# A change to a kernel

A Trainium2 kernel in raw Bass. Each change is traced through the code before it is run; then its result is given, and at the end why.

## The inputs

The reference program's inputs, by name, type and shape:

~~~text
x: float32 [16, 256, 512]
ctx_2048: float32 [16, 256, 512]
mask_Bx1x2048_fk1: float32 [16, 1, 512]
L0_attn_w_q: float32 [512, 2048]
L0_attn_w_kv: float32 [512, 1024]
L0_attn_w_dense: float32 [2048, 512]
L0_xattn_Wq: float32 [256, 256]
L0_xattn_bq: float32 [256]
L0_xattn_Wk: float32 [256, 256]
L0_xattn_bk: float32 [256]
L0_xattn_Wv: float32 [256, 256]
L0_xattn_bv: float32 [256]
L0_ffn_Wg: float32 [8, 512]
L0_ffn_W1: float32 [8, 256, 512]
L0_ffn_W2: float32 [8, 512, 256]
L0_ffn_W3: float32 [8, 256, 512]
L0_ffn_bias: float32 [8]
~~~

## The kernel

This version passes the check below. Parts that the changes do not touch are left out, as marked.

~~~python
from contextlib import ExitStack
import concourse.bass as bass
from concourse import mybir
F32 = mybir.dt.float32
F32R = mybir.dt.float32r
BF16 = mybir.dt.bfloat16
I32 = mybir.dt.int32
ACT = mybir.ActivationFunctionType
ALU = mybir.AluOpType
AX = mybir.AxisListType
P = 128
BANK = 512
LN_EPS = 1e-5
def wait_alone(eng, sem, value, past):
    if not isinstance(value, int):
        value = eng.to_reg(value)
    eng.wait_ge(*past)
    eng.wait_ge(sem, value)
def attention_phase(nc, x_rows, w_q, w_kv, w_dense, x1_rows, TOKENS, HIDDEN, SEQ, HEADS, GROUPS):
# ... lines 20 to 23 left out
    NH = G * HPG
# ... lines 25 to 27 left out
    UNITS = 2 * NH
# ... lines 29 to 32 left out
    XT_STEPS = {UNITS - 2: (0, 2), UNITS - 1: (2, KT)}
    NEG = -1.0e30
    with ExitStack() as ctx:
# ... lines 36 to 74 left out
        consts = sem("consts")
# ... lines 76 to 110 left out
        def tokens(rows, pair):
            return rows[pair].rearrange("(n p) h -> p n h", p=P)
# ... lines 113 to 132 left out
        SPLIT_AT_TURN = ({6: 0, 7: 1, UNITS - 1: 2}, {7: 0, 8: 1})
# ... lines 134 to 145 left out
        with nc.Block() as block:
            @block.sync
            def _(sp):
                sp.sem_inc(stored, 16)
# ... lines 150 to 157 left out
                def body(t, kind, half):
# ... lines 159 to 168 left out
                    rows = x_rows if half == 0 else x1_rows
                    sp.dma_start(acc[:], tokens(rows, t - half * PAIRS)).then_inc(acc_loaded, 16)
# ... lines 171 to 178 left out
            def _(pool):
# ... lines 180 to 195 left out
                def body(t, kind, half):
                    for u in range(UNITS):
                        s = u % 2
                        wait_alone(pool, rinv_done, UNITS * t + u + 1, (consts, 6))
# ... lines 200 to 205 left out
            def _(act):
# ... lines 207 to 220 left out
                def probs_transposed(t, u):
                    act.wait_ge(pT_filled, UNITS * t + u + 1)
                    nc.scalar.activation(pT[0][:, u % 4, :], ps_pT[u % 2][:, 0:3 * P], ACT.Copy).then_inc(pT_high, 1)
                def exponentials(t, u):
                    s = u % 2
                    act.wait_ge(max_done, UNITS * t + u + 1)
# ... lines 227 to 250 left out
                def body(t, kind, half):
                    last = kind == "last"
                    for u in range(UNITS):
# ... lines 254 to 269 left out
                    probs_transposed(t, UNITS - 1)
# ... lines 271 to 285 left out
            def _(dve):
# ... lines 287 to 319 left out
                def maxima(t, u):
                    s = u % 2
                    dve.wait_ge(s_filled, UNITS * t + u + 1)
# ... lines 323 to 325 left out
                def normaliser(t, u):
                    s = u % 2
                    dve.wait_ge(exp_done, UNITS * t + u + 1)
                    nc.vector.reciprocal(rinv[:, s, :], rowsum[:, s, :]).then_inc(rinv_done, 1)
                    dve.wait_ge(rinv_done, UNITS * t + u + 1)
                    nc.vector.tensor_scalar(probs[:, s, 0:P], probs[:, s, 0:P], rinv[:, s, 0:1], None,
                                            ALU.mult).then_inc(probs_done_first, 1)
                def pT_low_part(t, u):
                    dve.wait_ge(pT_high, UNITS * t + u + 1)
# ... lines 335 to 344 left out
                dve.sem_inc(c_low, 1)
                dve.sem_inc(d_added, 1)
# ... lines 347 to 368 left out
                def body(t, kind, half):
                    last = kind == "last"
                    for u in range(UNITS):
# ... lines 372 to 395 left out
                        if UNITS - 4 <= u:
                            add_dense(t, 0, u - (UNITS - 4))
                    pT_low_part(t, UNITS - 1)
# ... lines 399 to 419 left out
            def _(pe):
                def product3(out, w, w_at, m, m_at, first=True, last=True):
                    for a, b, st, en in ((0, 0, first, False), (0, 1, False, False), (1, 0, False, last)):
# ... lines 423 to 478 left out
                def transposes(t, u):
                    s = u % 2
                    pe.wait_ge(probs_done_first, UNITS * t + u + 1)
                    pe.wait_ge(probs_done, UNITS * t + u + 1)
# ... lines 483 to 485 left out
                def values_product(t, n):
                    m, b = unit(2 * n)
                    g, s = m // HPG, 2 * n % 4
                    pe.wait_ge(pT_low, UNITS * t + 2 * n + 2)
# ... lines 490 to 521 left out
                def body(t, kind, half):
                    last = kind == "last"
                    for u in range(UNITS):
# ... lines 525 to 534 left out
                        if u == UNITS - 4:
                            pe.wait_ge(w_low, NCH * (half + 1))
                        if UNITS - 4 <= u:
                            dense(t, 0, u - (UNITS - 4))
                    transposes(t, UNITS - 1)
# ... lines 540 to 559 left out
def cross_attention_phase(nc, x1_seq, context_seq, mask, mask_cols, w_qT, b_q, w_kT, b_k, w_vT, b_v, aux_dram, rinv_dram, x2_seq):
    B, C, T = x1_seq.shape
    DH = 16
    HQ = 4
    QUADS = C // (DH * HQ)
    CT = C // P
    TBL = T // P
    SIDE = P // 2
    AUX, MASKROWS, AUXROWS = 3 * DH, 6, 8
    MAXROWS, EXPROWS = AUX + MASKROWS, AUX + AUXROWS
# ... lines 570 to 572 left out
    UNITS = 2 * TBL
# ... lines 574 to 576 left out
    assert T == BANK and DH == 16 and QUADS == 4 and CT == 2 and TBL == 4
    with ExitStack() as ctx:
# ... lines 579 to 584 left out
        stack = sb("stack", [P, QUADS, 2, 2, T], F32R)
        probs = sb("probs", [P, 2, 2, 2, T])
        v_stack = sb("v_stack", [P, TBL, C // DH, 32])
# ... lines 588 to 599 left out
        late = sb("late", [2 * DH, 4, 2, T], F32R)
# ... lines 601 to 603 left out
        mask_rows, one_minus, neg_row = (probs[0:B, 0, i // 2, i % 2, :] for i in range(3))
        max_rows = probs[0:B, 1].rearrange("b p i t -> b (p i) t").rearrange("b (r s) t -> b r s t", r=2)
# ... lines 606 to 613 left out
        nm_rows = sb("nm_rows", [2 * HQ, T])
# ... lines 615 to 619 left out
        r_b, x_res, y = (out_tiles[:, i, :, :] for i in range(3))
        aux = out_tiles[0:B].rearrange("b i q t -> b (i q t)").rearrange("b (r s t) -> b r s t", r=MASKROWS, s=2)
# ... lines 622 to 625 left out
        consts = sem("consts")
# ... lines 627 to 651 left out
        stacked = [sem(f"stacked{q}") for q in range(QUADS)]
# ... lines 653 to 659 left out
        e_filled = sem("e_filled")
# ... lines 661 to 669 left out
        y_done = sem("y_done")
        xres_clear = sem("xres_clear")
        xres_loaded = sem("xres_loaded")
        y_stored = sem("y_stored")
# ... lines 674 to 698 left out
            return at if where is None else FILLS * where[0] + PRO + at - (1 if kind(where) == "last" else 0)
        def tile_no(b, name):
            return 4 * b + TILES.index(name)
        def score_fills(last):
            order = []
            for q, k in TURNS:
                for p in range(2):
                    order.append(("E", q, k, p))
                    if not (last and q >= 2):
                        order.append(("M", q, k, p))
            return order
        SCORES = {"prologue": [("M", q, k, p) for q in (2, 3) for k in range(TBL) for p in range(2)],
                  "body": score_fills(False), "tail": score_fills(False), "last": score_fills(True)}
        TURN_ROUND = (0, len(SCORES["body"]) // 2)
        def slots(where):
            if where == "prologue":
                return [(i + 2) % 3 for i in range(len(SCORES[where]))]
            out = [1, 2]
            for i in range(len(SCORES[where])):
                out.append(out[-2] if i in TURN_ROUND else 3 - out[-1] - out[-2])
            return out[2:]
        SLOTS = {k: slots(k) for k in SCORES}
        assert SLOTS["prologue"][-2:] == [1, 2] and SLOTS["body"][-2:] == [1, 2]
        def slot_of(where, fill):
            return SLOTS[where][SCORES[where].index(fill)]
        def user_before(where, before, fill):
            i = SCORES[where].index(fill)
            mine = SLOTS[where][i]
            for j in range(i - 1, -1, -1):
                if SLOTS[where][j] == mine:
                    return 0, SCORES[where][j]
            if before is not None:
                for j in range(len(SCORES[before]) - 1, -1, -1):
                    if SLOTS[before][j] == mine:
                        return -1, SCORES[before][j]
            return None
        def e_no(b, q, k, p):
            return UNITS * (QUADS * b + q) + 2 * k + p
        def m_no(b, q, k, p):
            return UNITS * (QUADS * b + q + 2) + 2 * k + p
        def loop(eng, body):
            body(0, True, False, False)
            with eng.Fori(1, B - 2) as b:
                body(b, False, False, False)
            body(B - 2, False, True, False)
            body(B - 1, False, True, True)
        def static(b):
            return isinstance(b, int)
        def head_cols(t, p):
            return t.rearrange("c (q d p i) -> c p q i d", q=QUADS, d=DH, p=2, i=2)[:, p]
        with nc.Block() as block:
            @block.sync
            def _(sp):
                for n, t in enumerate((w_qT, w_kT, w_vT)):
                    sp.dma_start(w_stage[:, n, :, :], t.rearrange("(k p) o -> p k o", p=P)).then_inc(w_loaded, 16)
                sp.dma_start(bias_v[:], b_v.to_broadcast([P, C])).then_inc(w_loaded, 16)
                sp.dma_start(mask_rows, mask).then_inc(mrow_loaded, 16)
                def load_xc(b):
                    sp.dma_start(x_in[:], x1_seq[b].rearrange("(k p) t -> p k t", p=P)).then_inc(xc_loaded, 16)
                    sp.dma_start(c_in[:], context_seq[b].rearrange("(k p) t -> p k t", p=P)).then_inc(xc_loaded, 16)
                def load_mask_b(b):
                    sp.dma_start(mask_b[:], mask[b].rearrange("(o t) -> o t", o=1).to_broadcast([P, T])).then_inc(mask_b_loaded, 16)
                def load_mask_col(b):
                    sp.dma_start(mask_col[:], mask_cols[b]).then_inc(mask_col_loaded, 16)
                def load_mask_r(b):
                    sp.dma_start(mask_r[:], mask[b].rearrange("(o c t) -> o c t", o=1, c=32)
                                 .to_broadcast([HQ, 32, TC])).then_inc(mask_r_loaded, 16)
                def load_biases():
                    with nc.allow_non_contiguous_dma(reason="two small vectors"):
                        for n, src in (("q", b_q), ("k", b_k)):
                            heads = src.rearrange("(u d p i) h -> h u i d p", u=2, d=DH, p=2, i=2)
                            for q in range(QUADS):
                                for i in range(2):
                                    r = 2 * DH * q + DH * i
                                    sp.dma_start(bias[n][r:r + DH, :], heads[q // 2, q % 2, i]).then_inc(w_loaded, 16)
                def stack_half(b, q, i):
                    base = 2 * DH * q if q < QUADS - 1 else 0
                    of = tile if q < QUADS - 1 else late
                    src = slice(base + DH * i, base + DH * (i + 1))
                    for n, (query, key) in enumerate(PAIRS):
# ... lines 779 to 787 stand in the diff
                    if not (static(b) and b == 0):
                        wait_alone(sp, stacked[QUADS - 1], STACKS * b, (consts, 4))
                    sp.dma_start(late[:].bitcast(F32), tile[P - 2 * DH:P].bitcast(F32)).then_inc(late_copied, 16)
                def stack_negmax(b, q):
                    wait_alone(sp, nm_rows_done, QUADS * b + q + 1, (consts, 4))
                    for i in range(2):
                        r = SIDE * i + MAXROWS
                        sp.dma_start(stack[r:r + 2, q, 0, :, :].bitcast(F32),
                                     nm_rows[HQ * i:HQ * (i + 1), :]).then_inc(nm_stacked, 16)
                def sums_out(g, q):
                    wait_alone(sp, o_out, g + 1, (consts, 4))
                    if not (static(g) and g == 0):
                        wait_alone(sp, r_done, g, (consts, 4))
                    sp.dma_start(sums[:], o_sb[DH::32, q, :]).then_inc(sums_loaded, 16)
                def reciprocals_out(g, q):
                    wait_alone(sp, r_done, g + 1, (consts, 4))
                    sp.dma_start(rinv_dram[q].rearrange("(p c) -> p c", p=P), r_out[:]).then_inc(r_stored, 16)
                def reciprocals_in(g, q):
# ... lines 806 to 819 stand in the diff
                load_mask_r(0)
                load_biases()
                sp.wait_ge(aux_step, AUX_STEPS)
                for p in range(2):
                    sp.dma_start(aux_dram[:, 0:MASKROWS, :, p, :], aux).then_inc(aux_stored, 16)
                    sp.dma_start(aux_dram[:, MASKROWS:AUXROWS, :, p, :], max_rows).then_inc(aux_stored, 16)
                sp.wait_ge(aux_stored, 64)
                sp.wait_ge(xs_low, 1)
                sp.wait_ge(cs_low, 1)
                load_xc(1)
                sp.wait_ge(tile_low, 4)
                stack_quad(0, 0)
                stack_quad(0, 1)
                load_mask_b(1)
# ... lines 834 to 845 stand in the diff
                        reciprocals_out(g - 2, 2)
                    stack_negmax(b, 1)
                    if not first:
                        sums_out(g - 1, 3)
                    stack_half(b, 3, 1)
                    if not first:
                        reciprocals_in(g - 2, 2)
                    if not tail:
                        wait_alone(sp, xs_low, b + 2, (consts, 4))
                        wait_alone(sp, cs_low, b + 2, (consts, 4))
                        load_xc(b + 2)
                    if not last:
                        wait_alone(sp, v_done, QUADS * (b + 1), (consts, 4))
                        load_mask_col(b + 1)
                    if not first:
# ... lines 861 to 870 stand in the diff
                        copy_late(b + 1)
                    if not first:
                        reciprocals_in(g - 1, 3)
                    if not tail:
# ... lines 875 to 880 stand in the diff
                    sums_out(g + 1, 1)
# ... lines 882 to 893 stand in the diff
                        stack_negmax(b + 1, 0)
                    sums_out(g + 2, 2)
                    if not last:
                        stack_half(b + 1, 2, 1)
                    reciprocals_in(g + 1, 1)
                loop(sp, body)
                sums_out(QUADS * B - 1, 3)
# ... lines 901 to 908 stand in the diff
                nc.gpsimd.memset(ident[:], 0.0).then_inc(consts, 1)
                nc.gpsimd.memset(minus_half[:], -0.5).then_inc(consts, 1)
                nc.gpsimd.memset(v_stack[:], 0.0).then_inc(consts, 1)
                pool.wait_ge(consts, 3)
                nc.gpsimd.affine_select(out=ident[:], in_=ident[:], compare_op=ALU.not_equal, fill=1.0, base=0,
                                        pattern=[[-1, P]], channel_multiplier=1).then_inc(consts, 1)
                nc.gpsimd.memset(v_stack[:, :, :, DH:DH + 1], 1.0).then_inc(consts, 1)
                def norm_scale(b):
                    wait_alone(pool, aggr_done, CT * (b + 1), (consts, 5))
                    nc.gpsimd.tensor_scalar(rstd[:], mv[:, :, 1], LN_EPS, None, ALU.add).then_inc(norm_step, 1)
                    pool.wait_ge(norm_step, 3 * b + 1)
                    nc.gpsimd.tensor_tensor(rstd[:], rstd[:], minus_half[:], ALU.pow).then_inc(norm_step, 1)
                    pool.wait_ge(norm_step, 3 * b + 2)
                    nc.gpsimd.tensor_tensor(shift[:], mv[:, :, 0], rstd[:], ALU.mult).then_inc(norm_step, 1)
                    wait_alone(pool, norm_step, 3 * b + 3, (consts, 5))
                    nc.gpsimd.tensor_scalar(shift[:], shift[:], -1.0, None, ALU.mult).then_inc(scale_done, 1)
                def low(dst, full, high, high_sem, n, out_sem):
                    pool.wait_ge(high_sem, n)
                    nc.gpsimd.tensor_tensor(dst, full, high.bitcast(F32), ALU.subtract).then_inc(out_sem, 1)
                def context_low(b):
                    low(cs[1][:], c_in[:], cs[0][:], cs_high, b + 1, cs_low)
                def x_low(b):
                    low(xs[1][:], xn[:], xs[0][:], xs_high, b + 1, xs_low)
                def tile_low_part(b, name):
                    n, p = name[0], int(name[1])
                    low(tile[:, SPLIT[n][1], p, :], raw[n][:, p, :], tile[:, SPLIT[n][0], p, :], tile_high, tile_no(b, name) + 1, tile_low)
                def values(b, q):
                    if q == 0:
                        wait_alone(pool, vbias_done, 2 * (b + 1), (consts, 5))
                        wait_alone(pool, mask_col_loaded, 16 * (b + 1), (consts, 5))
                    if not (static(b) and b == 0):
                        wait_alone(pool, o_filled, QUADS * (b - 1) + q + 1, (consts, 5))
                    for k in range(TBL):
                        ins = nc.gpsimd.tensor_scalar(
                            v_stack[:, k, HQ * q:HQ * q + HQ, 0:DH],
# ... lines 944 to 949 stand in the diff
                    if q == 0:
                        pool.wait_ge(xres_loaded, 16 * HQ * (b + 1))
                        if not (static(b) and b == 0):
                            pool.wait_ge(y_stored, 16 * HQ * b)
                    pool.wait_ge(o_scaled, g + 2)
                    nc.gpsimd.tensor_tensor(y[:, q, :], r_b[:, q, :], x_res[:, q, :], ALU.add).then_inc(y_done, 1)
                pool.wait_ge(consts, 5)
                pool.sem_inc(o_scaled, 1)
                norm_scale(0)
                context_low(0)
                x_low(0)
                for name in TILES:
# ... lines 962 to 967 stand in the diff
                context_low(1)
                x_low(1)
                def body(b, first, tail, last):
                    g = QUADS * b
                    values(b, 3)
                    if not last:
                        for name in TILES[:3]:
                            tile_low_part(b + 1, name)
                    if not first:
                        residual(b - 1, g - 2, 2)
                    if not last:
# ... lines 979 to 984 stand in the diff
                        values(b + 1, 0)
                        values(b + 1, 1)
                    if not tail:
                        context_low(b + 2)
                    residual(b, g, 0)
                    if not tail:
                        x_low(b + 2)
                    if not last:
                        values(b + 1, 2)
                    residual(b, g + 1, 1)
# ... lines 995 to 1000 stand in the diff
                for n, name in enumerate("qk"):
                    for k in range(CT):
                        for p in range(2):
                            ins = nc.scalar.activation(
                                w[name][0][:, k, p * P:(p + 1) * P].rearrange("c (q i d) -> c q i d", q=QUADS, i=2),
                                head_cols(w_stage[:, n, k, :], p), ACT.Copy)
                    ins.then_inc(w_high, 1)
                nc.scalar.activation(w["v"][0][:], w_stage[:, 2, :, :], ACT.Copy).then_inc(w_high, 1)
                def context_high(b):
                    act.wait_ge(xc_loaded, 32 * (b + 1))
                    if not (static(b) and b == 0):
                        act.wait_ge(vbias_done, 2 * b)
                    nc.scalar.activation(cs[0][:], c_in[:], ACT.Copy).then_inc(cs_high, 1)
                def normalised(b):
                    act.wait_ge(scale_done, b + 1)
                    if not (static(b) and b == 0):
                        act.wait_ge(xs_low, b)
                    for k in range(CT):
                        nc.scalar.activation(xn[:, k, :], x_in[:, k, :], ACT.Identity, bias=shift[:, k:k + 1],
                                             scale=rstd[:, k:k + 1]).then_inc(xn_done, 1)
                def x_high(b):
                    act.wait_ge(xn_done, CT * (b + 1))
                    nc.scalar.activation(xs[0][:], xn[:], ACT.Copy).then_inc(xs_high, 1)
                def tile_high_part(b, name):
                    n, p = name[0], int(name[1])
                    act.wait_ge(raw_done, tile_no(b, name) + 1)
                    if name == TILES[0] and not (static(b) and b == 0):
                        act.wait_ge(stacked[0], STACKS * b)
                        act.wait_ge(stacked[1], STACKS * b)
                        act.wait_ge(stacked[2], STACKS * b)
                        act.wait_ge(late_copied, 16 * b)
                    nc.scalar.activation(tile[:, SPLIT[n][0], p, :], raw[n][:, p, :], ACT.Copy).then_inc(tile_high, 1)
                def negmax_rows(where, b, q):
                    g = QUADS * b + q
                    ahead = 0 if where is None else (1 if q == 0 else 0)
                    act.wait_ge(proj_filled, fill_no(where, f"m{q}", ahead) + 1)
                    if not (static(g) and g == 0):
                        act.wait_ge(nm_stacked, 32 * g)
                    nc.scalar.activation(nm_rows[:], ps_p[0:2 * HQ, :], ACT.Copy).then_inc(nm_rows_done, 1)
                def exps(where, b, q, k, p):
                    act.wait_ge(e_filled, e_no(b, q, k, p) + 1)
                    ps = ps_s[slot_of(kind(where), ("E", q, k, p))]
                    nc.scalar.activation(probs[:, k % 2, p, :, :], ps[:], ACT.Exp, scale=0.25).then_inc(e_done, 1)
                def output(g, q):
                    act.wait_ge(o_filled, g + 1)
                    if not (static(g) and g < QUADS):
                        act.wait_ge(o_scaled, g - QUADS + 2)
                    nc.scalar.activation(o_sb[:, q, :], ps_o[:], ACT.Copy).then_inc(o_out, 1)
                context_high(0)
                normalised(0)
                x_high(0)
                for name in TILES:
                    tile_high_part(0, name)
                context_high(1)
                normalised(1)
                x_high(1)
                negmax_rows(None, 0, 0)
                def body(b, first, tail, last):
                    g = QUADS * b
                    where = (b, "last" if last else "tail" if tail else "body")
                    for q, k in TURNS:
                        exps(where, b, q, k, 0)
                        if k == 0 and not (first and q == 0):
                            output(g + q - 1, (q - 1) % QUADS)
                        exps(where, b, q, k, 1)
                        if k == 0 and not (last and q == QUADS - 1):
                            negmax_rows(where, b + (q + 1) // QUADS, (q + 1) % QUADS)
                        if not last:
                            for name, at in (("k0", (0, 1)), ("k1", (0, 2)), ("q0", (0, 3)), ("q1", (1, 0))):
                                if at == (q, k):
                                    tile_high_part(b + 1, name)
                        if not tail:
                            if (q, k) == (2, 3):
                                context_high(b + 2)
                            if (q, k) == (3, 1):
                                normalised(b + 2)
                            if (q, k) == (3, 2):
                                x_high(b + 2)
                loop(act, body)
                output(QUADS * B - 1, 3)
            @block.vector
            def _(dve):
# ... lines 1083 to 1150 left out
                def split_maxima(g):
                    highs, lows = (nm_split[:, :, :, s, :].rearrange("t k i p -> t k p i") for s in range(2))
                    dve.wait_ge(m_reduced, UNITS * (g + 1))
# ... lines 1154 to 1178 left out
                def body(b, first, tail, last):
                    g = QUADS * b
                    where = (b, "last" if last else "tail" if tail else "body")
                    for q, k in TURNS:
# ... lines 1183 to 1195 left out
                        if k == TBL - 1 and not (first and q == 0):
                            masked_reciprocal(g + q - 1, b + (q - 1) // QUADS, (q - 1) % QUADS)
                loop(dve, body)
                masked_reciprocal(QUADS * B - 1, B - 1, 3)
            @block.tensor
            def _(pe):
# ... lines 1202 to 1240 left out
                def negmax_transpose(where, b, q):
                    pe.wait_ge(nm_low, QUADS * b + q + 1)
                    for k in range(TBL):
                        ins = nc.tensor.transpose(ps_p[0:2 * HQ, k * P:(k + 1) * P],
# ... lines 1245 to 1255 left out
                def max_scores(where, before, b, q, k, p):
                    quad = (q + 2) % QUADS
                    if k == 0 and p == 0:
                        pe.wait_ge(stacked[quad], STACKS * (b + (q + 2) // QUADS + 1))
                    ps = score_slot(where, before, b, ("M", q, k, p))
                    for i in range(2):
                        rows = slice(SIDE * i, SIDE * i + MAXROWS)
                        ins = nc.tensor.matmul(ps[:, i, :], stack[rows, quad, 0, p, k * P:(k + 1) * P],
                                               stack[rows, quad, 1, p, :], start=True, stop=True)
                    ins.then_inc(m_filled, 1)
                def exp_scores(where, before, b, q, k, p):
# ... lines 1267 to 1269 left out
                    for i in range(2):
                        rows = slice(SIDE * i, SIDE * i + EXPROWS)
                        ins = nc.tensor.matmul(ps[:, i, :], stack[rows, q, 1, p, k * P:(k + 1) * P],
                                               stack[rows, q, 0, p, :], start=True, stop=True)
                    ins.then_inc(e_filled, 1)
                def values_product(g, q, k):
                    pe.wait_ge(e_done, UNITS * g + 2 * k + 2)
# ... lines 1277 to 1279 left out
                    for h in range(HQ):
                        ins = nc.tensor.matmul(ps_o[32 * h:32 * h + 32, :], v_stack[:, k, HQ * q + h, :],
# ... lines 1282 to 1301 left out
                def body(b, first, tail, last):
                    g = QUADS * b
                    where = (b, "last" if last else "tail" if tail else "body")
                    here, before = kind(where), "prologue" if first else "body"
                    for q, k in TURNS:
                        for p in range(2):
# ... lines 1308 to 1310 left out
                            if p == 0:
# ... lines 1312 to 1315 left out
                                elif not first:
# ... lines 1317 to 1325 left out
                values_product(QUADS * B - 1, QUADS - 1, TBL - 1)
def in_steps(eng, steps, step, first=2, last=2):
    for n in range(first):
        step(n, n // 2, n % 2)
    end = steps - last
    with eng.Fori(first // 2, end // 2) as t:
# ... lines 1332 to 1341 left out
def experts_scratch(nc):
    E, T, H = 8, 4096, 512
    return [nc.dram_tensor("rows_by_expert", [E * (T + P) + P, H + 4], F32, kind="Internal").ap()]
def experts_phase(nc, out, w_gT, w_13T, w_2T, bias, rows):
    GT, H = BANK, out.shape[1]
    GROUPS = (out.shape[0] - P) // GT
    x2_rows = out[0:GROUPS * GT].rearrange("(g n) h -> g n h", n=GT)
    T = GROUPS * GT
# ... lines 1350 to 1360 left out
    with ExitStack() as ctx:
# ... lines 1362 to 1375 left out
        route_tokens(nc, x2_rows, out, w_gT, w_13T, w_2T, bias, rows, w13, w13_raw, [xT_high, xT_low], w2, ident, tile_expert, tile_expert_int,
                     tile_row_int, GROUPS, GT, TB, KT, FT, T, H, E, REGION, PAD_ROW, W0, W1, BEST, TOKEN, ROW, TILES, PASSES)
        run_experts(nc, rows, out, w13, w2, ident, tile_expert, tile_expert_int, tile_row_int,
                    KT, FT, FF, H, E, W0, W1, BEST, TOKEN, ROW, TILES, PASSES)
def route_tokens(nc, x2_rows, out, w_gT, w_13T, w_2T, bias, rows, w13, w13_raw, xT, w2, ident, tile_expert, tile_expert_int,
                 tile_row_int, GROUPS, GT, TB, KT, FT, T, H, E, REGION, PAD_ROW, W0, W1, BEST, TOKEN, ROW, TILES, PASSES):
    with ExitStack() as ctx:
# ... lines 1383 to 1440 left out
        consts = sem("consts")
# ... lines 1442 to 1474 left out
        with nc.Block() as block:
            @block.sync
            def _(sp):
# ... lines 1478 to 1484 left out
                sp.dma_start(rows[PAD_ROW:PAD_ROW + P], pad_rows[:]).then_inc(pad_tile_out, 16)
# ... lines 1486 to 1495 left out
            def _(pool):
# ... lines 1497 to 1521 left out
                def send(G, i, blocks):
                    wait_alone(pool, placed, G + 1, (consts, 11))
                    for n in blocks:
                        for k in range(2):
                            nc.gpsimd.indirect_dma_start(rows, bass.IndirectOffsetOnAxis(place_int[i][:, n, k:k + 1], 0),
                                                         xn[i][:, n, :], None).then_inc(scattered[i], 16)
                def group(G, t, i):
                    first, last = isinstance(G, int) and G == 0, isinstance(G, int) and G == GROUPS - 1
                    if not first:
# ... lines 1531 to 1533 left out
                    if not first:
# ... lines 1535 to 1543 left out
                for e in range(E):
                    nc.gpsimd.indirect_dma_start(rows, bass.IndirectOffsetOnAxis(pad_place[:, e:e + 1], 0),
# ... lines 1546 to 1709 left out
def run_experts(nc, rows, out, w13, w2, ident, tile_expert, tile_expert_int, tile_row_int,
                KT, FT, FF, H, E, W0, W1, BEST, TOKEN, ROW, TILES, PASSES):
    LAST_ROW = rows.shape[0] - P
    with ExitStack() as ctx:
# ... lines 1714 to 1747 left out
        which = sem("which")
        meta_done = sem("meta_done")
        place_done = sem("place_done")
        with nc.Block() as block:
            @block.sync
            def _(sp):
                def tile(u, t, i):
# ... lines 1755 to 1758 left out
                    sp.dma_start(row[i][:], rows[bass.ds(r, P), :]).then_inc(row_loaded[i], 16)
                in_steps(sp, TILES, tile, last=1)
            @block.gpsimd
            def _(pool):
# ... lines 1763 to 1771 left out
                in_steps(pool, TILES, tile, first=4, last=3)
# ... lines 1773 to 1793 left out
            def _(dve):
                S = 3
# ... lines 1796 to 1828 left out
                dve.sem_inc(y_copied, 1)
                low(0, 0)
                meta(0, 0, 0)
                in_steps(dve, TILES, tile, first=4, last=3)
                y_copy(TILES - 1, (TILES - 1) % 2)
            @block.tensor
            def _(pe):
# ... lines 1836 to 1856 left out
                def tile(u, t, i):
                    first = isinstance(u, int) and u == 0
                    e = expert_of(u)
                    e_before = None if first else expert_of(u - 1)
                    pe.wait_ge(x_low, u + 1)
                    m = 0
                    for j in range(KT):
                        for a, c in PASSES:
                            if m == 9 and not first:
# ... lines 1866 to 1873 left out
                    if not first:
# ... lines 1875 to 1879 left out
def decoder_layer(nc, x, context, mask, mask_cols, a_wq, a_wkv, a_wd, x_wq, x_bq, x_wk, x_bk, x_wv, x_bv,
                  f_wg, f_w13, f_w2, f_bias, out):
    B, S, H = x.shape
    GROUPS = 4
    HEADS = a_wq.shape[1] // P
    x1 = nc.dram_tensor("x1", [B, S, H], F32, kind="Internal").ap()
    x2 = out[0:B * S].rearrange("(b s) h -> b s h", s=S)
    aux = nc.dram_tensor("mask_rows_split", [B, 8, 2, 2, H], F32, kind="Internal").ap()
# ... lines 1888 to 1890 left out
    attention_phase(nc, by_512(x), a_wq, a_wkv, a_wd, by_512(x1), B * S, H, S, HEADS, GROUPS)
    cross_attention_phase(nc, x1, context, mask, mask_cols, x_wq, x_bq, x_wk, x_bk, x_wv, x_bv, aux, rinv, x2)
    experts_phase(nc, out, f_wg, f_w13, f_w2, f_bias, *experts_scratch(nc))
def kernel(**inputs):
# ... lines 1895 to 1898 left out
    B, S, H = a["x"].shape
    C = a["L0_xattn_Wq"].shape[0]
    mask = a["mask_Bx1x2048_fk1"].reshape(B, H)
    def by_quads(w):
        return w.reshape(4, 4, 16, -1).transpose(0, 2, 1, 3).reshape(C, -1)
    laid = {
# ... lines 1905 to 1907 left out
        "mask_cols": mask.reshape(B, H // 128, 128).transpose(0, 2, 1),
# ... lines 1909 to 1925 left out
    out = nc.dram_tensor("out", [B * S + P, H], F32, kind="ExternalOutput").ap()
    decoder_layer(nc, *args, out)
    r = run_bass_kernel_spmd(nc, [arrays], core_ids=[0])
    return r.results[0]["out"][0:B * S].reshape(B, S, H)
~~~

## The check

Each version is built for the chip and then run in the instruction-level simulator with its race detector on. The run must end, and the outputs must be finite and agree with the reference within bounds. A version can fail by a data race, a semaphore race, a deadlock, NaN or inf, wrong values, a read of memory that it has not written, or a refusal by the build. The simulator fills memory that was never written with NaN and refuses most reads of bytes that still belong to an earlier tile.

## Change 1, to the kernel above

~~~diff
--- before.py
+++ after.py
@@ -779,9 +779,12 @@
                         r = SIDE * i + DH * n
                         sp.dma_start(stack[r:r + DH, q, :, :, :].bitcast(F32),
                                      of[src, query:key + 1:key - query].bitcast(F32)).then_inc(stacked[q], 16)
-                    r = SIDE * i + AUX
-                    sp.dma_start(stack[r:r + AUXROWS, q].bitcast(F32), aux_dram[b]).then_inc(stacked[q], 16)
+                def stack_aux(b, q):
+                    for i in range(2):
+                        r = SIDE * i + AUX
+                        sp.dma_start(stack[r:r + AUXROWS, q].bitcast(F32), aux_dram[b]).then_inc(stacked[q], 16)
                 def stack_quad(b, q):
+                    stack_aux(b, q)
                     for i in range(2):
                         stack_half(b, q, i)
                 def copy_late(b):
@@ -806,14 +809,6 @@
                     wait_alone(sp, r_stored, 16 * (g + 1), (consts, 4))
                     sp.dma_start(r_b[:, q, :], rinv_dram[q].rearrange("(j o t) -> j o t", j=HQ, o=1)
                                  .to_broadcast([HQ, 32, T])).then_inc(r_loaded[q], 16)
-                def rows(seq, b, j):
-                    return seq[b].rearrange("(q j d) t -> j d q t", q=QUADS, j=HQ)[j]
-                def load_res(b):
-                    for j in range(HQ):
-                        sp.dma_start(x_res[32 * j:32 * j + DH, :, :], rows(x1_seq, b, j)).then_inc(xres_loaded, 16)
-                def store_y(b):
-                    for j in range(HQ):
-                        sp.dma_start(rows(x2_seq, b, j), y[32 * j:32 * j + DH, :, :]).then_inc(y_stored, 16)
                 load_xc(0)
                 load_mask_b(0)
                 load_mask_col(0)
@@ -834,12 +829,11 @@
                 stack_quad(0, 2)
                 copy_late(0)
                 stack_negmax(0, 0)
-                sp.wait_ge(xres_clear, 1)
-                load_res(0)
                 def body(b, first, tail, last):
                     g = QUADS * b
                     if not first:
                         wait_alone(sp, e_filled, UNITS * g, (consts, 4))
+                    stack_aux(b, 3)
                     wait_alone(sp, late_copied, 16 * (b + 1), (consts, 4))
                     stack_half(b, 3, 0)
                     if not first:
@@ -861,10 +855,12 @@
                         reciprocals_out(g - 1, 3)
                         load_mask_r(b)
                     if not last:
+                        wait_alone(sp, e_filled, UNITS * (g + 1), (consts, 4))
+                        stack_aux(b + 1, 0)
+                    stack_negmax(b, 2)
+                    if not last:
                         wait_alone(sp, tile_low, 4 * (b + 2), (consts, 4))
-                        wait_alone(sp, e_filled, UNITS * (g + 1), (consts, 4))
                         stack_half(b + 1, 0, 0)
-                    stack_negmax(b, 2)
                     sums_out(g, 0)
                     if not last:
                         stack_half(b + 1, 0, 1)
@@ -875,6 +871,7 @@
                         load_mask_b(b + 2)
                     if not last:
                         wait_alone(sp, e_filled, UNITS * (g + 2), (consts, 4))
+                        stack_aux(b + 1, 1)
                         stack_half(b + 1, 1, 0)
                     reciprocals_out(g, 0)
                     stack_negmax(b, 3)
@@ -882,12 +879,9 @@
                     if not last:
                         stack_half(b + 1, 1, 1)
                     reciprocals_in(g, 0)
-                    if not first:
-                        wait_alone(sp, y_done, g, (consts, 4))
-                        store_y(b - 1)
-                        load_res(b)
                     if not last:
                         wait_alone(sp, e_filled, UNITS * (g + 3), (consts, 4))
+                        stack_aux(b + 1, 2)
                         stack_half(b + 1, 2, 0)
                     reciprocals_out(g + 1, 1)
                     if not last:
@@ -901,8 +895,6 @@
                 for back in (2, 1):
                     reciprocals_out(QUADS * B - back, QUADS - back)
                     reciprocals_in(QUADS * B - back, QUADS - back)
-                sp.wait_ge(y_done, QUADS * B)
-                store_y(B - 1)
                 sp.wait_ge(y_stored, 16 * HQ * B)
             @block.gpsimd
             def _(pool):
@@ -944,6 +936,14 @@
                             v_raw[:, k, HQ * DH * q:HQ * DH * (q + 1)].rearrange("p (h d) -> p h d", h=HQ),
                             mask_col[:, k:k + 1], None, ALU.mult)
                     ins.then_inc(v_done, 1)
+                def rows(seq, b, j):
+                    return seq[b].rearrange("(q j d) t -> j d q t", q=QUADS, j=HQ)[j]
+                def load_res(b):
+                    for j in range(HQ):
+                        nc.gpsimd.dma_start(x_res[32 * j:32 * j + DH, :, :], rows(x1_seq, b, j)).then_inc(xres_loaded, 16)
+                def store_y(b):
+                    for j in range(HQ):
+                        nc.gpsimd.dma_start(rows(x2_seq, b, j), y[32 * j:32 * j + DH, :, :]).then_inc(y_stored, 16)
                 def residual(b, g, q):
                     pool.wait_ge(r_loaded[q], 16 * (b + 1))
                     nc.gpsimd.tensor_tensor(r_b[:, q, :], o_sb[:, q, :], r_b[:, q, :], ALU.mult).then_inc(o_scaled, 1)
@@ -962,6 +962,8 @@
                     tile_low_part(0, name)
                 pool.wait_ge(aux_stored, 64)
                 nc.gpsimd.memset(x_res, 0.0).then_inc(xres_clear, 1)
+                pool.wait_ge(xres_clear, 1)
+                load_res(0)
                 for q in range(3):
                     values(0, q)
                 norm_scale(1)
@@ -979,6 +981,9 @@
                         tile_low_part(b + 1, TILES[3])
                     if not first:
                         residual(b - 1, g - 1, 3)
+                        wait_alone(pool, y_done, g, (consts, 5))
+                        store_y(b - 1)
+                        load_res(b)
                     if not tail:
                         norm_scale(b + 2)
                     if not last:
@@ -995,6 +1000,8 @@
                 loop(pool, body)
                 residual(B - 1, QUADS * B - 2, 2)
                 residual(B - 1, QUADS * B - 1, 3)
+                pool.wait_ge(y_done, QUADS * B)
+                store_y(B - 1)
             @block.scalar
             def _(act):
                 act.wait_ge(w_loaded, 16 * 20)
~~~

### Trace

1. Hunks in order.
 - 779: aux rows leave `stack_half` for `stack_aux(b, q)`; touches `stack` rows 48..55 and 112..119, `stacked[q]`, `aux_dram`.
 - 806: `rows`, `load_res`, `store_y` leave the sync queue.
 - 834: sync drops its wait on `xres_clear` and `load_res(0)`; `stack_aux(b, 3)` joins the body start.
 - 861: `stack_aux(b+1, 0)` after the `e_filled` wait; `stack_negmax(b, 2)` goes before the `tile_low` wait.
 - 875, 882: `stack_aux(b+1, 1)` and `(b+1, 2)` added; sync loses the `y_done` wait with `store_y`/`load_res`.
 - 901: the last `y_done` wait and store leave sync.
 - 944 to 1000: the same helpers on gpsimd; `load_res(0)` after the memset, store and load after `residual(b - 1, g - 1, 3)`, final store after the loop.

2. Count on `stacked[q]`. Before, each half gave two pair DMAs and one aux DMA, times two halves: 6 x 16 = 96. Now there are two aux and four pair DMAs: 96 again. Calls for q=3 are one `stack_aux(b, 3)` per body; q=0..2 get batch 0 from `stack_quad` and later batches from the body under `not last`. Each (b, q) has one aux call, so `STACKS` still matches.

3. Does an early aux write hit rows still read? `stack_aux(b+1, 0)` follows `e_filled >= UNITS*(g+1)`, so batch b's quad 0 exp matmuls are complete; its max matmuls come earlier on the PE. `(b+1, 1)` follows `UNITS*(g+2)`, `(b+1, 2)` follows `UNITS*(g+3)`, and `(b, 3)` follows `UNITS*g`, the end of batch b-1. For b=0 the quad is fresh and `aux_stored >= 64` was waited for. These waits hold the reads off.

4. Rows 54, 55 of plane 0 are written by both aux and `stack_negmax`. Can negmax of the same batch land first? It waits for `nm_rows_done`, which derives from max scores, and `max_scores` begins with `pe.wait_ge(stacked[quad], STACKS * ...)`, the full 96 with aux included. The aux write is therefore complete first.

5. Can aux increments of batch b+1 satisfy a wait meant for batch b? The scalar queue waits for `stacked[0] >= STACKS*(b+1)` at (0,1) in body b. Before the new aux DMA is issued, the PE has seen that full count, and all its increments have landed. Moreover E(0,3,1) is fill 14; its slot's previous user is fill 11, whose slot was freed by fill 8, E(0,2,0), an exp issued after the scalar wait. `copy_late(b+1)` waits for `stacked[3]` after aux and both halves of batch b on the same sequencer, with the next aux still unissued. No mixed count appears.

6. Order of `stack_negmax(b, 2)`. It needs `negmax_rows` at (1,0) on scalar, reached after tile parts k0, k1, q0 and `output(g, 0)`. That output needs `o_scaled >= g-2`, residual g-4, already behind the pool. None waits for the sync queue's later halves of batch b+1, so moving it forward makes no cycle.

7. Gpsimd transfers. The operands are fp32 to fp32 plain copies between DRAM and SBUF, legal on that queue. `memset(x_res)` follows `aux_stored >= 64`, and `pool.wait_ge(xres_clear, 1)` precedes `load_res(0)`. `xres_loaded` totals 64 after batch 0, 128 after body 1, 64*(b+1) in general, as `residual(b, g, 0)` waits. In body b, `y_done >= g = 4b` covers every add of batch b-1, so store reads finished `y` and load overwrites a consumed `x_res`. `y_stored >= 64*b` protects `y`. The final store follows `y_done >= 4B`, and sync waits for `64*B`. `rows` is defined before use.

8. What else did the removed sync wait `y_done >= g` order? `reciprocals_in(G, q)` is complete in print: it waits for `r_stored >= 16*(G+1)` and writes `r_b[:, q, :]`. The earlier reader of those bytes is residual G-4, which reads `r_b` twice: the multiply that increments `o_scaled`, then the add into `y` that increments only `y_done`. Which wait covers the add?

9. The pool starts `o_scaled` at 1, so multiply r raises it to r+2. `output(G)` waits for `o_scaled >= G-2`, which proves multiply G-4 only. The add of G-4 is proved by multiply G-3, issued after it, hence by `sums_out(G+1, ...)`.
 - G=g: `sums_out(g+1, 1)` precedes `reciprocals_in(g, 0)`.
 - G=g+1: `sums_out(g+2, 2)` precedes it.
 - G=g-2: `sums_out(g-1, 3)` precedes it.
 - G=g-1: `sums_out(g, 0)` precedes it.
 Each lies one output behind, the last body included, taking gpsimd's stream as in order per core on the same partitions.

10. The tail lacks that next output. Take B=4 as an example: after the loop comes `sums_out(15, 3)`, then `reciprocals_in(14, 2)` and `reciprocals_in(15, 3)`. For G=14 the add of residual 10 precedes multiply 11, proved by output 15's `o_scaled >= 13`. For G=15 the add of residual 11 must be finished; output 15 proves multiply 11 alone, and no output 16 exists.

11. Before the change, the last body (g=12) had `wait_alone(sp, y_done, 12)`, which covers adds 0..11, exactly that add. Now this wait sits on gpsimd, and sync sees `y_done` nowhere; its `y_stored` wait comes after the load.

12. Is there another path? In its last body the pool gives `values(3, 3)` before residual 11, so `v_done` proves nothing about the add; `tile_low` has no part there. Later pool increments are `o_scaled`, `y_done`, `xres_loaded` and `y_stored`; scalar waits for `o_scaled` at most 13, and residual 12 raises 14. `r_done` and `r_stored` come from DVE and the sync DMA. Part of the DVE code is left out; no printed line lets it observe the add. Thus the pool add reads `r_b[:, 3, :]` while the last broadcast DMA writes it with nothing between them. In time the add would usually be finished, but a delayed gpsimd is not excluded.

13. Weighing: the stack split, counts, operands and progress hold. The one fault is the lost order between the add of residual 4B-5 and `reciprocals_in(4B-1, 3)`. Values would most likely stay right in an ordinary run, so the expected failure is a report from the race detector. The remaining doubt is the DVE lines left out and how the detector judges accesses far apart in time.

Verdict before the run: it fails with a data race (chance of passing: 32 in 100).

### Result

The version failed with a data race.

~~~text
RaceCondition: Single-core race (core 0)
WRITE(b_out_tiles) without proper synchronization with prior op READ(b_out_tiles) which is Pool instruction #957, but this WRITE is only synchronized with Pool instructions through #956. The current op is SDMA packets on HWDGE queue of SP (qSPDynamicHW) engines 0,1,2,3 (#1012 on engine 0).
Prior Instruction I-6862 :  PL TensorTensor wait:S[b_o_scaled]>=61 out=[dt.float32@b_out_tiles_set+5632:[[6144, 128], [1, 512]]] in=[dt.float32@b_out_tiles_set+1536:[[6144, 128], [1, 512]], dt.float32@b_out_tiles_set+3584:[[6144, 128], [1, 512]]] op=AluOpType.add  update:S[b_y_done]++1
Current Instruction I-6486 :  SP DMACopy wait:S[b_r_stored]>=1024 out=[dt.float32@b_out_tiles_set+1536:[[6144, 128], [1, 1], [1, 512]]] in=[dt.float32@row_sum_inverses_set+6144:[[512, 4], [0, 32], [1, 512]]] queue=qSPDynamicHW mode=Copy oob_is_err=True cce_op=AluOpType.bypass single_packet=False ant_dge_precooked=False  update:S[b_r_loaded3]+=16
~~~

## Trying a fix

Steps 10 to 12 found it. With `r_stored` at 1024 = 16*64, B is 16: the SP write is `reciprocals_in(63, 3)`, and Pool #957, waiting for `o_scaled` 61, is residual 59's add. Sync must observe `y_done` 60 after the loop, before that load.

~~~diff
--- before.py
+++ after.py
@@ -893,4 +893,5 @@
                 loop(sp, body)
                 sums_out(QUADS * B - 1, 3)
+                sp.wait_ge(y_done, QUADS * (B - 1))
                 for back in (2, 1):
                     reciprocals_out(QUADS * B - back, QUADS - back)
~~~

A count of 60 proves adds 0 to 59, and the `y_done` wait before `store_y(b - 1)` orders later increments behind them. Residual 59 needs only `reciprocals_in(59, 3)`, issued in the last body, so no cycle arises. Both stores and residual loads stay on gpsimd. The report came at the last sync load of the cross-attention phase, so little of that phase remains hidden; the final store, the experts phase after it and the value comparison are the remaining risk. Chance of passing: 91 in 100.

The patched version passed the check.

The pass confirms that waiting for 60 adds orders the reported pair; the patched version was not run on a chip. The patch cures the fault and keeps all stores and residual loads on gpsimd. It also holds the tail's load 62 behind add 59, though that load needs add 58 alone.

## Why change 1 failed

The rule comes from the code and the message: a wait on the multiply's increment does not cover the add that follows it. Before the change, sync's `wait_alone(sp, y_done, g, (consts, 4))` before `store_y` covered that add in the last body. On a chip a late Pool could read new reciprocals. The intervening output, DMAs and reciprocal make that unlikely in time, but nothing forbids it; not run.

The trace in hindsight. The forecast was right, and by the real cause. Steps 10 to 12 decided it.

Step 2 is false: "four pair DMAs: 96 again". `AUX = 3 * DH` with row offset `DH * n` points to three pairs per half, so six pair and two aux DMAs, 128 on each side. `PAIRS` is left out, so this is inferred. Step 4 repeats it in "the full 96"; likely 128. Both conclusions survive.

Step 2's match with `STACKS`, step 5's `TILES` and `TURNS` order and step 12's DVE lines rested on left-out code. The result settles the DVE doubt: nothing there ordered the add. The patched version's pass agrees with step 9, since the loads inside the loop needed no new wait.

To carry over. When a wait leaves a queue, list every later access on that queue that the wait also ordered, and recount the last trips after the loop, where no next iteration may be left whose semaphore proves that the previous reader finished.
